# Tail scheduling of the routing pipeline: LayerNorm statistics on the Vector engine and router-logit waits on the Tensor engine

A Trainium2 kernel in raw Bass, reviewed for correctness before it was run.

## The reference

~~~python
import numpy as np
import jax
import jax.numpy as jnp
def _softmax(x, axis=-1):
    return jax.nn.softmax(x, axis=axis)
def _gelu(x):
    return jax.nn.gelu(x, approximate=True)
def _silu(x):
    return jax.nn.silu(x)
def _sigmoid(x):
    return jax.nn.sigmoid(x)
def _layernorm(x, axis=-1, eps=1e-05):
    m = jnp.mean(x, axis=axis, keepdims=True)
    v = jnp.var(x, axis=axis, keepdims=True)
    return (x - m) / jnp.sqrt(v + eps)
def _scatter_add(tgt, idx, src, axis=0):
    return tgt.at[idx].add(src)
def _segment_sum(src, seg, n):
    return jax.ops.segment_sum(src, seg, n)
kernel_name = 'mk_flamingo_gated_d1_seqx_r4_370548'
def setup_inputs(seed: int=0):
    np.random.seed(seed)
    _w = jnp.asarray
    def _rec_inputs():
        import jax
        import jax.numpy as jnp
        _rk = jax.random.key(seed)
        x = -0.0003929 + 0.9999 * jax.random.normal(jax.random.fold_in(_rk, 1), (4, 1024, 256), jnp.float32)
        _lenS = 1024 - jax.random.randint(jax.random.fold_in(_rk, 7), (4,), 0, max(1, 1024 // 4) + 1, jnp.int32)
        _lenS2 = 154 - jax.random.randint(jax.random.fold_in(_rk, 8), (4,), 0, max(1, 154 // 4) + 1, jnp.int32)
        _ctx_1024P = jax.random.normal(jax.random.fold_in(_rk, 11), (4, 16, 256), jnp.float32)
        _ctx_1024c = jax.random.dirichlet(jax.random.fold_in(_rk, 511), 0.3 * jnp.ones((16,), jnp.float32), (4, 154))
        _ctx_1024t = jnp.einsum('bsk,bkd->bsd', _ctx_1024c, _ctx_1024P)
        _ctx_1024t = _ctx_1024t * jax.lax.rsqrt(jnp.mean(jnp.square(_ctx_1024t)) + 1e-12) * 0.953939
        ctx_1024 = 2.81802e-05 + 1.00001 * (_ctx_1024t + 0.3 * jax.random.normal(jax.random.fold_in(_rk, 611), (4, 154, 256), jnp.float32))
        _validS = jnp.arange(1024)[None, :] < _lenS[:, None]
        _validS2 = jnp.arange(154)[None, :] < _lenS2[:, None]
        _causal = jnp.tril(jnp.ones((1024, 1024), dtype=bool))
        mask_BxS2_ik0 = jnp.where(jnp.broadcast_to(_validS2[:, :], (4, 154)), 0, 1).astype(jnp.int32)
        _g = jax.random.normal(jax.random.fold_in(_rk, 9001), (2, 1), jnp.float32)
        _g = jnp.sign(_g) * jnp.maximum(jnp.abs(_g), 1.0) + (_g == 0) * 1.0
        g_xattn = _g[0]
        g_ffn = _g[1]
        return (x, ctx_1024, mask_BxS2_ik0, g_xattn, g_ffn)
    x, ctx_1024, mask_BxS2_ik0, g_xattn, g_ffn = _rec_inputs()
    def _L0_xattn_setup():
        import jax, jax.numpy as jnp
        import numpy as np
        D = 256
        NEG = -1000000000.0
        key = jax.random.key(seed)
        ks = jax.random.split(key, 9)
        B, Lq, Lk, d = (8, 512, 512, D)
        s = 1.0 / np.sqrt(d)
        return {'hm_tokens': jax.random.normal(ks[0], (B, Lq, d), jnp.float32), 'text_tokens': jax.random.normal(ks[1], (B, Lk, d), jnp.float32), 'text_mask': jax.random.randint(ks[2], (B, Lk), 0, 2, jnp.int32), 'Wq': jax.random.normal(ks[3], (d, d), jnp.float32) * s, 'bq': jnp.zeros((d,), jnp.float32), 'Wk': jax.random.normal(ks[4], (d, d), jnp.float32) * s, 'bk': jnp.zeros((d,), jnp.float32), 'Wv': jax.random.normal(ks[5], (d, d), jnp.float32) * s, 'bv': jnp.zeros((d,), jnp.float32)}
    _L0_xattn_all = _L0_xattn_setup()
    _L0_xattn_in = {k: v for k, v in _L0_xattn_all.items() if k in ('Wq', 'bq', 'Wk', 'bk', 'Wv', 'bv')}
    del _L0_xattn_all
    def _L0_ffn_setup():
        import jax, jax.numpy as jnp
        import numpy as np
        B, L, D, E, K, DFF = (2, 512, 256, 8, 2, 1024)
        key = jax.random.key(seed)
        kx, kr, kg, ku, kd = jax.random.split(key, 5)
        scale = 0.02
        return {'x': jax.random.normal(kx, (B, L, D), dtype=jnp.float32), 'Wr': jax.random.normal(kr, (E, D), dtype=jnp.float32) * scale, 'Wg': jax.random.normal(kg, (E, DFF, D), dtype=jnp.float32) * scale, 'Wu': jax.random.normal(ku, (E, DFF, D), dtype=jnp.float32) * scale, 'Wd': jax.random.normal(kd, (E, D, DFF), dtype=jnp.float32) * scale}
    _L0_ffn_all = _L0_ffn_setup()
    _L0_ffn_in = {k: v for k, v in _L0_ffn_all.items() if k in ('Wr', 'Wg', 'Wu', 'Wd')}
    del _L0_ffn_all
    return {'x': x, 'ctx_1024': ctx_1024, 'mask_BxS2_ik0': mask_BxS2_ik0, 'g_xattn': g_xattn, 'g_ffn': g_ffn, 'L0_xattn_Wq': _L0_xattn_in['Wq'], 'L0_xattn_bq': _L0_xattn_in['bq'], 'L0_xattn_Wk': _L0_xattn_in['Wk'], 'L0_xattn_bk': _L0_xattn_in['bk'], 'L0_xattn_Wv': _L0_xattn_in['Wv'], 'L0_xattn_bv': _L0_xattn_in['bv'], 'L0_ffn_Wr': _L0_ffn_in['Wr'], 'L0_ffn_Wg': _L0_ffn_in['Wg'], 'L0_ffn_Wu': _L0_ffn_in['Wu'], 'L0_ffn_Wd': _L0_ffn_in['Wd']}
def reference(x, ctx_1024, mask_BxS2_ik0, g_xattn, g_ffn, L0_xattn_Wq, L0_xattn_bq, L0_xattn_Wk, L0_xattn_bk, L0_xattn_Wv, L0_xattn_bv, L0_ffn_Wr, L0_ffn_Wg, L0_ffn_Wu, L0_ffn_Wd):
    import jax
    import jax.numpy as jnp
    def _L0_xattn_ref(hm_tokens, text_tokens, text_mask, Wq, bq, Wk, bk, Wv, bv):
        import jax, jax.numpy as jnp
        import numpy as np
        D = 256
        NEG = -1000000000.0
        d = hm_tokens.shape[-1]
        Q = hm_tokens @ Wq + bq
        K = text_tokens @ Wk + bk
        V = text_tokens @ Wv + bv
        scores = jnp.einsum('bqd,bkd->bqk', Q, K) / jnp.sqrt(jnp.float32(d))
        scores = jnp.where(text_mask[:, None, :] == 0, jnp.float32(NEG), scores)
        attn = jax.nn.softmax(scores, axis=-1)
        return jnp.einsum('bqk,bkd->bqd', attn, V)
    def _L0_ffn_ref(x, Wr, Wg, Wu, Wd):
        import jax, jax.numpy as jnp
        import numpy as np
        B, L, D, E, K, DFF = (2, 512, 256, 8, 2, 1024)
        Bb, Ll, Dd = x.shape
        T = Bb * Ll
        xt = x.reshape(T, Dd)
        logits = jnp.einsum('td,ed->te', xt, Wr)
        scores = jax.nn.softmax(logits, axis=-1)
        k_scores, k_ids = jax.lax.top_k(scores, K)
        eps = jnp.finfo(x.dtype).eps
        k_w = k_scores / (k_scores.sum(axis=-1, keepdims=True) + eps)
        combine = jnp.sum(jax.nn.one_hot(k_ids, E, dtype=x.dtype) * k_w[..., None], axis=1)
        g = jnp.einsum('td,efd->etf', xt, Wg)
        u = jnp.einsum('td,efd->etf', xt, Wu)
        h = jax.nn.relu(g) * u
        out_e = jnp.einsum('etf,edf->etd', h, Wd)
        out = jnp.einsum('te,etd->td', combine, out_e)
        return out.reshape(Bb, Ll, Dd)
    x = x + jnp.tanh(g_xattn[0]) * _L0_xattn_ref(_layernorm(x, axis=-1), ctx_1024, mask_BxS2_ik0, L0_xattn_Wq, L0_xattn_bq, L0_xattn_Wk, L0_xattn_bk, L0_xattn_Wv, L0_xattn_bv)
    x = x + jnp.tanh(g_ffn[0]) * _L0_ffn_ref(_layernorm(x, axis=-1), L0_ffn_Wr, L0_ffn_Wg, L0_ffn_Wu, L0_ffn_Wd)
    return x
_drawn_inputs = setup_inputs
def setup_inputs(seed=0):
    import zlib
    import numpy as np
    out = dict(_drawn_inputs(seed))
    spreads = {'L0_xattn_bq': (0.0, 0.311), 'L0_xattn_bk': (0.0, 0.8), 'L0_xattn_bv': (0.0, 0.1)}
    factors = {}
    for name, (base, spread) in spreads.items():
        noise = np.random.default_rng([zlib.crc32(name.encode()), seed]).standard_normal(out[name].shape)
        drawn = base * np.exp(spread * noise) if base else spread * noise
        out[name] = jnp.asarray(drawn.astype(out[name].dtype))
    for name, factor in factors.items():
        out[name] = (out[name] * factor).astype(out[name].dtype)
    return out
~~~

## The kernel before

This version passed the check below.

Parts that the change does not touch are left out, as marked.

~~~python
from contextlib import ExitStack
import concourse.bass as bass
from concourse import mybir
ALU = mybir.AluOpType
ACT = mybir.ActivationFunctionType
AX = mybir.AxisListType
F32 = mybir.dt.float32
F32R = mybir.dt.float32r
BF16 = mybir.dt.bfloat16
I32 = mybir.dt.int32
P = 128
NB, S, D = 4, 1024, 256
T = NB * S
LC = 154
CH = LC // 2
KC = D // P
NT = S // P
TQ = NT // 2
E, F = 8, 1024
FC = F // P
Q = 4
FQ = FC // Q
WCOLS = 2 * KC * F + FC * D
PIECE = 1024
PIECES = WCOLS // PIECE
PIECE_AFTER = [slice(0, 1), slice(1, 2), slice(0, 0), slice(2, 3)]
HALVES = 2
B = HALVES * P
MIN_BLOCKS = 3
REGION = T + B
ROW = D + 2 * E
LN_EPS = 1e-5
K_EPS = 2.0 ** -23
SCATTERED = 16 * 2 * TQ
FREE = 1
MASKED = -1e9 * 16.0
BELOW = -1e30
# ... lines 38 to 51 left out
def build(nc, x, ctx_t, w_small, mask, bq, bk, bv, gates, wr_t, w_experts, out):
    rows_dram = nc.dram_tensor("rows_by_expert", [E * REGION, ROW], F32).ap()
    with ExitStack() as whole:
        def sb(name, shape, dt, stack=whole):
            return stack.enter_context(nc.sbuf_tensor(name, shape, dt))
        def sem(name):
            return whole.enter_context(nc.semaphore(name))
        ps = whole.enter_context(nc.psum_tensor("ps", [P, 8, 512], F32))
# ... lines 60 to 220 left out
        x2t_split_hi = sem("x2t_split_hi")
        x2t_split = sem("x2t_split")
        logits_t_ready = sem("logits_t_ready")
        logits_t_read = sem("logits_t_read")
# ... lines 225 to 583 left out
        def _(dve):
# ... lines 585 to 625 left out
                dve.scalar_tensor_tensor(shift[n][:], moments[n][:, :, 0], -1.0, rstd[n][:], ALU.mult, ALU.mult
                                         ).then_inc(rstd_ready[n], 1)
            def normalise(n, b, source, result, ready):
                dve.wait_ge(rstd_ready[n], b + 1)
                for t in range(TQ):
                    last = dve.tensor_scalar(result[:, t, :], source[:, t, :], moments[n][:, t, 0:1],
                                             rstd[n][:, t:t + 1], ALU.subtract, ALU.mult)
                last.then_inc(ready[0], 1)
            def split_turned(b, q, split_hi, lo, hi, rows_of, split):
                dve.wait_ge(split_hi, b * 2 + q + 1)
                dve.tensor_tensor(lo[q][0:rows_of], turned[q][0:rows_of], hi[q][0:rows_of].bitcast(F32),
                                  ALU.subtract).then_inc(split, 1)
            def scores(b, q):
                if q == 0:
                    step.mark(dve.tensor_copy(bias_now[:], bias_all[:, bass.ds(b * LC, LC)]))
                    step.settle()
                dve.wait_ge(scored, b * 2 + q + 1)
                dve.sem_inc(dve_waited)
                for t in range(TQ):
                    last = dve.tensor_tensor_reduce(
                        out=sc[:, q * TQ + t, :], in0=prods[q][:, t // 2, (t % 2) * D:(t % 2) * D + LC],
                        in1=bias_now[:], scale=-float(D) ** -0.5, scalar=3e38, op0=ALU.add, op1=ALU.min,
                        accum_out=neg_max[:, q * TQ + t:q * TQ + t + 1])
                last.then_inc(maxed, 1)
            def scale_attention(b):
                dve.wait_ge(exped, b * 2 + 2)
                step.mark(dve.reciprocal(exp_inv[:], exp_sum[:]))
                step.settle()
                step.mark(dve.tensor_scalar(att_scale[:], exp_inv[:], gate[:, 0:1], None, ALU.mult))
                step.settle()
            def residual(b, q):
                if q == 0:
                    dve.wait_ge(x_res_loaded, b * 16 + 16)
                dve.wait_ge(attended, b * 2 + q + 1)
                for t in range(q * TQ, (q + 1) * TQ):
                    last = dve.scalar_tensor_tensor(
                        x2[:, t, :], prods[q][:, (t % TQ) // 2, (t % 2) * D:(t % 2 + 1) * D],
                        att_scale[:, t:t + 1], x_res[:, t, :], ALU.mult, ALU.add)
                last.then_inc(x2_made, 1)
            def read_logits(b):
                dve.wait_ge(logits_ready, b + 1)
                dve.tensor_reduce(logits[:], logits_ps.rearrange("p t two e -> p t e two"), AX.X, ALU.add
                                  ).then_inc(logits_read, 1)
            def choose_experts(b):
                lg = logits[:]
                fall = falling[:].unsqueeze(1).broadcast_to([P, NT, E])
                dve.wait_ge(logits_read, b + 1)
                step.mark(dve.tensor_reduce(best[:], lg, AX.X, ALU.max))
                step.settle()
                dve.tensor_tensor(below[:], lg, best[:].unsqueeze(2).broadcast_to([P, NT, E]), ALU.subtract
                                  ).then_inc(below_ready, 1)
                dve.wait_ge(below_ready, b + 1)
                def choose(k):
                    step.mark(dve.tensor_reduce(best[:], cand[:], AX.X, ALU.max))
                    step.settle()
                    step.mark(dve.tensor_tensor(chosen[:, k], cand[:],
                                                best[:].unsqueeze(2).broadcast_to([P, NT, E]), ALU.is_equal))
                    step.settle()
                step.mark(dve.tensor_scalar(cand[:], below[:], 0.0, None, ALU.is_ge))
                step.settle()
                step.mark(dve.tensor_tensor(cand[:], cand[:], fall, ALU.mult))
                step.settle()
                choose(0)
                step.mark(dve.scalar_tensor_tensor(place[:].rearrange("p t e -> p (t e)"),
                                                   chosen[:, 0].rearrange("p t e -> p (t e)"), BELOW,
                                                   below[:].rearrange("p t e -> p (t e)"), ALU.mult, ALU.add))
                step.settle()
                dve.tensor_reduce(second[:], place[:], AX.X, ALU.max).then_inc(second_ready, 1)
                dve.wait_ge(second_ready, b + 1)
                step.mark(dve.tensor_tensor(cand[:], place[:], second[:].unsqueeze(2).broadcast_to([P, NT, E]),
                                            ALU.is_ge))
                step.settle()
                step.mark(dve.tensor_tensor(cand[:], cand[:], fall, ALU.mult))
                step.settle()
                choose(1)
                dve.tensor_tensor(picked[:], chosen[:, 0], chosen[:, 1], ALU.add).then_inc(picked_ready, 1)
            def weigh_choice(b):
                dve.wait_ge(route_exped, b + 1)
                step.mark(dve.tensor_reduce(e_sum[:], ex[:], AX.X, ALU.add))
                step.settle()
                step.mark(dve.scalar_tensor_tensor(den[:], e_sum[:], K_EPS, ratio[:], ALU.mult, ALU.add))
                step.settle()
                step.mark(dve.tensor_scalar(den[:], den[:], 1.0, None, ALU.add))
                step.settle()
                step.mark(dve.reciprocal(w_first[:], den[:]))
                step.settle()
                step.mark(dve.tensor_scalar(w_first[:], w_first[:], gate[:, 1:2], None, ALU.mult))
                step.settle()
                step.mark(dve.tensor_tensor(w_second[:], w_first[:], ratio[:], ALU.mult))
                step.settle()
                dve.tensor_tensor(cand[:], chosen[:, 0], w_first[:].unsqueeze(2).broadcast_to([P, NT, E]), ALU.mult)
                step.mark(dve.tensor_tensor(place[:], chosen[:, 1],
                                            w_second[:].unsqueeze(2).broadcast_to([P, NT, E]), ALU.mult))
                step.settle()
            def read_ranks(b):
                dve.wait_ge(ranked, b + 1)
                dve.tensor_tensor(next_slot[:], ranks.rearrange("p (t e) -> p t e", e=E),
                                  region0[:].unsqueeze(1).broadcast_to([P, NT, E]), ALU.add
                                  ).then_inc(ranks_read, 1)
            def find_slots(b):
                dve.wait_ge(rows_free, b + 1)
                row_weights = rows[:, :, D:ROW].rearrange("p t (e two) -> p t e two", two=2)[:, :, :, 0]
                step.mark(dve.tensor_tensor(row_weights, cand[:], place[:], ALU.add))
                step.settle()
                dve.wait_ge(ranks_read, b + 1 + FREE)
                step.mark(dve.tensor_reduce(picked_now[:], picked[:].rearrange("p t e -> p e t"), AX.X, ALU.add))
                step.settle()
                step.mark(dve.tensor_tensor(slot_of[:, 0], chosen[:, 0], next_slot[:], ALU.mult))
                step.mark(dve.tensor_tensor(slot_of[:, 1], chosen[:, 1], next_slot[:], ALU.mult))
                step.mark(dve.tensor_tensor(picked_before[:], picked_before[:], picked_now[:], ALU.add))
                step.settle()
                step.mark(dve.tensor_reduce(slots[:], slot_of[:].rearrange("p k t e -> p (k t) e"), AX.X, ALU.add))
                step.settle()
                dve.tensor_copy(slots_i[:], slots[:]).then_inc(slots_ready, 1)
            def attend_and_route(a, b, l):
                if b is not None:
                    dve.wait_ge(x2_made, b * 2 + 2)
                    for q in range(2):
                        measure(1, q, x2)
                    find_variance(1)
                if a is not None:
                    scores(a, 0)
                if b is not None:
                    newton(1, b)
                    normalise(1, b, x2, xn2, xn2_ready)
                if a is not None:
                    scores(a, 1)
                if b is not None:
                    if l is not None:
                        dve.wait_ge(x_loaded, l * 16 + 16)
                        measure(0, 0, x_ln)
                    for q in range(2):
                        split_turned(b, q, x2t_split_hi, t_lo, t_hi, P, x2t_split)
                    if l is not None:
                        measure(0, 1, x_ln)
                        find_variance(0)
                if a is not None:
                    split_turned(a, 0, pt_split_hi, p_lo, p_hi, CH, pt_split)
                    scale_attention(a)
                if b is not None:
                    read_logits(b)
                    if l is not None:
                        newton(0, l)
                    choose_experts(b)
                if a is not None:
                    split_turned(a, 1, pt_split_hi, p_lo, p_hi, CH, pt_split)
                if l is not None and b is None:
                    dve.wait_ge(x_loaded, l * 16 + 16)
                    for q in range(2):
                        measure(0, q, x_ln)
                    find_variance(0)
                    newton(0, l)
                if b is not None:
                    if a is not None:
                        dve.wait_ge(x2_stored, b * 16 + 16)
                        for q in range(2):
                            dve.wait_ge(xn2_ready[q], b + 1)
                if a is not None:
                    residual(a, 0)
                if b is not None:
                    weigh_choice(b)
                if a is not None:
                    residual(a, 1)
                if b is not None:
                    read_ranks(b)
                if l is not None:
                    for q in range(2):
                        split_turned(l, q, xt_split_hi, t_lo, t_hi, P, xt_split)
                if b is not None:
                    find_slots(b)
            dve.wait_ge(x_loaded, 16)
            for q in range(2):
                measure(0, q, x_ln)
            find_variance(0)
            dve.wait_ge(k_made, 1)
            for m in range(KC):
                for h in range(2):
                    cols = slice(h * 2 * LC, (h + 1) * 2 * LC)
                    last = dve.scalar_tensor_tensor(k_f[:, m, cols], ps[:, 2 * m + h, 0:2 * LC],
                                                    bias_cols[:, 1, m:m + 1], keep[:, cols], ALU.add, ALU.mult)
            last.then_inc(k_masked, 1)
            dve.wait_ge(k_split_hi, 1)
            dve.tensor_tensor(k_lo[:], k_f[:], k_hi[:].bitcast(F32), ALU.subtract).then_inc(k_split, 1)
            step.mark(dve.memset(picked_now[:], 0.0))
            newton(0, 0)
            dve.wait_ge(v_made, 1)
            dve.tensor_tensor(v_f[0:CH, :].rearrange("p (n d) -> p n d", d=D),
                              ps[0:CH, 4:8, :].rearrange("p k (n d) -> p (k n) d", d=D),
                              bv_row[0:CH, :].unsqueeze(1).broadcast_to([CH, 2 * NB, D]), ALU.add
                              ).then_inc(v_biased, 1)
            normalise(0, 0, x_ln, x_ln, xn_ready)
            dve.wait_ge(m_split_hi, 1)
            for m in range(KC):
                cols = slice(m * NB * LC, (m + 1) * NB * LC)
                dve.tensor_tensor(m_lo[:, cols].rearrange("p (h n) -> p h n", h=2),
                                  ps[:, 2 * m:2 * m + 2, 0:2 * LC],
                                  m_hi[:, cols].bitcast(F32).rearrange("p (h n) -> p h n", h=2), ALU.subtract)
            dve.wait_ge(bqk_made, 1)
            dve.tensor_tensor(bias_all[:].rearrange("p (h n) -> p h n", h=2), ps[:, 4:6, 0:2 * LC],
                              masked[:].rearrange("p (h n) -> p h n", h=2), ALU.add).then_inc(m_split, 1)
            for q in range(2):
                split_turned(0, q, xt_split_hi, t_lo, t_hi, P, xt_split)
            dve.wait_ge(v_split_hi, 1)
            dve.tensor_tensor(v_lo[0:CH, :], v_f[0:CH, :], v_hi[0:CH, :].bitcast(F32), ALU.subtract
                              ).then_inc(v_split, 1)
            dve.wait_ge(v_split, 1)
            attend_and_route(0, None, 1)
            with dve.Fori(0, NB - 2) as i:
                step.loop(i, DVE_STEPS)
                attend_and_route(i + 1, i, i + 2)
            step.leave(NB - 2)
            attend_and_route(NB - 1, NB - 2, None)
            attend_and_route(None, NB - 1, None)
            dve.wait_ge(counted, 1)
            dve.tensor_copy(count_row[:], ranks[:, 0:E])
            step.mark(dve.tensor_scalar(blocks_i[:], ranks[:, 0:E], float(B - 1), None, ALU.add))
            step.settle()
            step.mark(dve.tensor_scalar(blocks_i[:], blocks_i[:], B.bit_length() - 1, None,
                                        ALU.logical_shift_right))
            step.settle()
            step.mark(dve.tensor_scalar(block_f[:], blocks_i[:], float(MIN_BLOCKS), None, ALU.max))
            step.settle()
            step.mark(dve.tensor_scalar(last_row[:], block_f[:], -1.0, None, ALU.add))
            step.mark(dve.memset(first_f[:], 0.0))
            step.mark(dve.scalar_tensor_tensor(behind[:], block_f[:], -float(B), ranks[:, 0:E], ALU.mult, ALU.add))
            step.settle()
            step.mark(dve.tensor_scalar(both_row[:], behind[:], float(-P), None, ALU.is_gt))
            for e in range(1, E):
                step.mark(dve.tensor_tensor(first_f[:, e:e + 1], first_f[:, e - 1:e], block_f[:, e - 1:e], ALU.add))
                step.settle()
            dve.tensor_copy(first_row[:], first_f[:]).then_inc(plan_ready, 1)
            dve.wait_ge(plan_ready, 1)
            def piece(e, odd, c):
                cols = slice(c * PIECE, (c + 1) * PIECE)
                dve.wait_ge(w_split_hi, e * PIECES + (c + 1))
                dve.tensor_tensor(w_lo[1 - odd][:, cols], w_raw[:, cols], w_hi[1 - odd][:, cols].bitcast(F32),
                                  ALU.subtract).then_inc(w_split, 1)
            def make_h(q, blk):
                dve.wait_ge(u_copied[q], blk + 1)
                dve.scalar_tensor_tensor(ht[q][:], g_ps[q % 2], 0.0, u_sb[q % 2][:], ALU.max, ALU.mult
                                         ).then_inc(h_made[q], 1)
            def split_h(q, blk):
                dve.wait_ge(h_split_hi[q], blk + 1)
                dve.tensor_tensor(ht_lo[q][:], ht[q][:], ht_hi[q][:].bitcast(F32), ALU.subtract
                                  ).then_inc(h_split[q], 1)
            def split_x(blk):
                dve.wait_ge(bt_split_hi, blk + 1)
                dve.tensor_tensor(xt_lo[:], xt_ps, xt_hi[:].bitcast(F32), ALU.subtract).then_inc(bt_split, 1)
            def weigh_y(blk):
                dve.wait_ge(y_done, blk + 1 + FREE)
                dve.wait_ge(meta_loaded, blk * 16 + 16)
                dve.wait_ge(y_free, blk + FREE)
                for a in range(HALVES):
                    last = dve.tensor_scalar(y_sb[:, a, :], y_ps[:, a], weight_token[:, a, 0:1], None, ALU.mult)
                last.then_inc(y_weighted, 1)
            def one_block(blk, e=None, odd=None, pieces=(), start=False):
                for q in range(Q):
                    if q == Q - 1:
                        split_x(blk + 1)
                    make_h(q, blk)
                    split_h(q, blk)
                    if q == 1 and not start:
                        weigh_y(blk - 1)
                    for c in pieces[PIECE_AFTER[q]]:
                        piece(e, odd, c)
            def expert(e, odd, first=False, last=False):
                n = dve.value_load(last_row[0:1, bass.ds(e, 1)], min_val=MIN_BLOCKS - 1, max_val=T // B - 1)
                b0 = dve.value_load(first_row[0:1, bass.ds(e, 1)], min_val=0 if first else MIN_BLOCKS, max_val=T)
                if last:
                    with dve.Fori(0, n + 1) as j:
                        one_block(b0 + j)
                    weigh_y(b0 + n)
                    return
                one_block(b0, e, odd, range(0, 3), start=first)
                one_block(b0 + 1, e, odd, range(3, 6))
                with dve.Fori(2, n + 1) as j:
                    one_block(b0 + j)
            split_x(0)
            expert(0, 0, first=True)
            with dve.Fori(0, E // 2 - 1) as pair:
                expert(pair * 2 + 1, 1)
                expert(pair * 2 + 2, 0)
            expert(E - 1, 1, last=True)
        @block.tensor
        def _(pe):
            def product(o, lhs, rhs, first, last):
                pe.matmul(o, lhs[0], rhs[0], start=first, stop=False)
                pe.matmul(o, lhs[0], rhs[1], start=False, stop=False)
                return pe.matmul(o, lhs[1], rhs[0], start=False, stop=last)
            wk = [small_w(t, 0) for t in (prep_hi, prep_lo)]
            wv = [small_w(t, 1) for t in (prep_hi, prep_lo)]
            wq = [small_w(t, 2) for t in (prep_hi, prep_lo)]
            ctx = [ctx_hi, ctx_lo]
            kk = [k_hi, k_lo]
            pe.wait_ge(prep_split, 1)
            for m in range(KC):
                for h in range(2):
                    for k in range(KC):
                        last = product(ps[:, 2 * m + h, 0:2 * LC], [w[:, k, m * P:(m + 1) * P] for w in wk],
                                       [c[:, k, h * 2 * LC:(h + 1) * 2 * LC] for c in ctx], k == 0, k == KC - 1)
            last.then_inc(k_made, 1)
            pe.wait_ge(prep_split, 2)
            for n in range(2 * NB):
                for k in range(KC):
                    last = product(ps[0:CH, 4 + n // 2, (n % 2) * D:(n % 2 + 1) * D],
                                   [c[:, k, n * CH:(n + 1) * CH] for c in ctx], [w[:, k, :] for w in wv],
                                   k == 0, k == KC - 1)
            last.then_inc(v_made, 1)
            pe.wait_ge(k_split, 1)
            for m in range(KC):
                for h in range(2):
                    for k in range(KC):
                        last = product(ps[:, 2 * m + h, 0:2 * LC], [w[:, k, m * P:(m + 1) * P] for w in wq],
                                       [t[:, k, h * 2 * LC:(h + 1) * 2 * LC] for t in kk], k == 0, k == KC - 1)
            last.then_inc(m_made, 1)
            pe.wait_ge(v_biased, 1)
            for h in range(2):
                for k in range(KC):
                    last = product(ps[:, 4 + h, 0:2 * LC], [t[:, k, :] for t in (bq_hi, bq_lo)],
                                   [t[:, k, h * 2 * LC:(h + 1) * 2 * LC] for t in kk], k == 0, k == KC - 1)
            last.then_inc(bqk_made, 1)
            pe.wait_ge(m_split, 1)
            pe.wait_ge(consts_made, 1)
            tt = [[t_hi[q], t_lo[q]] for q in range(2)]
            def turn_tokens(b, source, ready, done):
                for q in range(2):
                    pe.wait_ge(ready[q], b + 1)
                    for k in range(KC):
                        for t in range(TQ):
                            last = pe.transpose(turned[q][:, k, t * P:(t + 1) * P],
                                                source[:, q * TQ + t, k * P:(k + 1) * P], ident[:])
                    last.then_inc(done, 1)
            def scores(b):
                for q in range(2):
                    pe.wait_ge(xt_split, b * 2 + q + 1)
                    for t in range(TQ):
                        for k in range(KC):
                            last = product(prods[q][:, t // 2, (t % 2) * D:(t % 2 + 1) * D],
                                           [a[:, k, t * P:(t + 1) * P] for a in tt[q]],
                                           [m[:, bass.ds(b * LC + k * NB * LC, D)] for m in (m_hi, m_lo)],
                                           k == 0, k == KC - 1)
                    last.then_inc(scored, 1)
            def turn_exps(b, q):
                pe.wait_ge(exped, b * 2 + q + 1)
                for c in range(2):
                    for t in range(TQ):
                        last = pe.transpose(turned[q][0:CH, c, t * P:(t + 1) * P],
                                            sc[:, q * TQ + t, c * CH:(c + 1) * CH], ident[:])
                last.then_inc(p_turned, 1)
            def attention(b, q):
                pe.wait_ge(pt_split, b * 2 + q + 1)
                for t in range(TQ):
                    for c in range(2):
                        last = product(prods[q][:, t // 2, (t % 2) * D:(t % 2 + 1) * D],
                                       [a[:, c, t * P:(t + 1) * P] for a in (p_hi[q], p_lo[q])],
                                       [v[:, bass.ds(b * (2 * D) + c * D, D)] for v in (v_hi, v_lo)],
                                       c == 0, c == 1)
                last.then_inc(attended, 1)
            def router_logits(b):
                for q in range(2):
                    for k in range(KC):
                        pe.matmul(logits_t_ps[:, q], wr_pair[:, k].rearrange("p two e -> p (two e)"),
                                  t_hi[q][:, k, :], start=k == 0, stop=False)
                        last = pe.matmul(logits_t_ps[0:E, q], wr_pair[:, k, 0, :], t_lo[q][:, k, :],
                                         start=False, stop=k == KC - 1)
                last.then_inc(logits_t_ready, 1)
            def turn_logits(b):
                pe.wait_ge(logits_t_read, b + 1)
                pe.sem_inc(pe_waited)
                for t in range(NT):
                    last = pe.transpose(logits_ps[:, t].rearrange("p two e -> p (two e)"),
                                        logits_t[:, t // TQ, (t % TQ) * P:(t % TQ + 1) * P],
                                        ident[0:2 * E, 0:2 * E])
                last.then_inc(logits_ready, 1)
            def rank_tokens(b):
                pe.wait_ge(picked_ready, b + 1)
                flat = picked[:].rearrange("p t e -> p (t e)")
                pe.matmul(ranks, earlier[:], flat, start=True, stop=False)
                pe.matmul(ranks.rearrange("p (t e) -> p t e", e=E), ones[:],
                          picked_before[:].unsqueeze(1).broadcast_to([P, NT, E]), start=False, stop=False)
                for back in range(1, NT):
                    last = pe.matmul(ranks[:, back * E:], ones[:], flat[:, 0:(NT - back) * E], start=False,
                                     stop=(back == NT - 1))
                last.then_inc(ranked, 1)
            def attend_and_route(a, b, l):
                if a is not None:
                    if b is not None:
                        pe.wait_ge(ranks_read, b + FREE)
                        pe.wait_ge(x2_made, b * 2 + 2)
                    scores(a)
                if b is not None:
                    turn_tokens(b, xn2, xn2_ready, x2_turned)
                    pe.wait_ge(x2t_split, b * 2 + 1)
                if a is not None:
                    turn_exps(a, 0)
                if b is not None:
                    pe.wait_ge(x2t_split, b * 2 + 2)
                    router_logits(b)
                    turn_logits(b)
                if a is not None:
                    if b is not None:
                        pe.wait_ge(logits_read, b + 1)
                    turn_exps(a, 1)
                    attention(a, 0)
                    attention(a, 1)
                if l is not None:
                    turn_tokens(l, x_ln, xn_ready, x_turned)
                if b is not None:
                    if a is not None:
                        pe.wait_ge(x2_made, b * 2 + 3)
                    else:
                        pe.wait_ge(ranks_read, b + FREE)
                    rank_tokens(b)
            turn_tokens(0, x_ln, xn_ready, x_turned)
            attend_and_route(0, None, 1)
            with pe.Fori(0, NB - 2) as i:
                attend_and_route(i + 1, i, i + 2)
            attend_and_route(NB - 1, NB - 2, None)
            attend_and_route(None, NB - 1, None)
            pe.wait_ge(slots_ready, NB)
            pe.matmul(ranks[:, 0:E], ones[:], picked_before[:], start=True, stop=True).then_inc(counted, 1)
            def gate_up(odd, q, blk):
                pe.wait_ge(h_made[(q + 2) % Q], (blk if q < 2 else blk + 1) + FREE)
                if q == 0:
                    pe.wait_ge(bt_split, blk + 1 + FREE)
                for up, bank in enumerate((g_ps[q % 2], u_ps[q % 2])):
                    for c in range(FQ):
                        for k in range(KC):
                            o = (up * KC + k) * F + (q * FQ + c) * P
                            mm = product(bank[:, c], [w[odd][:, o:o + P] for w in (w_hi, w_lo)],
                                         [xt_hi[:, k, :], xt_lo[:, k, :]], k == 0, k == KC - 1)
                mm.then_inc(gu_done[q], 1)
            def turn_x(blk):
                pe.wait_ge(block_loaded, blk * 16 + 16)
                pe.wait_ge(bt_split, blk + FREE)
                for k in range(KC):
                    for a in range(HALVES):
                        mm = pe.transpose(xt_ps[:, k, a * P:(a + 1) * P], block_rows[:, a, k * P:(k + 1) * P],
                                          ident[:])
                mm.then_inc(block_turned, 1)
            def down_half(odd, q, a, c):
                o = 2 * KC * F + (q * FQ + c) * D
                return product(y_ps[:, a], [t[q][:, c, a * P:(a + 1) * P] for t in (ht_hi, ht_lo)],
                               [w[odd][:, o:o + D] for w in (w_hi, w_lo)],
                               q == 0 and c == 0, q == Q - 1 and c == FQ - 1)
            def down(odd, q, blk, both=None):
                pe.wait_ge(h_split[q], blk + 1 + FREE)
                if q == 0:
                    pe.wait_ge(y_weighted, blk + FREE)
                down_half(odd, q, 0, 0)
                if both is None:
                    for c in range(FQ):
                        down_half(odd, q, 1, c)
                else:
                    with pe.If(both > 0):
                        for c in range(FQ):
                            down_half(odd, q, 1, c)
                mm = down_half(odd, q, 0, 1)
                if q == Q - 1:
                    mm.then_inc(y_done, 1)
            def one_block(before, odd, blk, both_before=None, both=None):
                gate_up(odd, 0, blk)
                if before is not None:
                    down(before, 2, blk - 1, both_before)
                gate_up(odd, 1, blk)
                turn_x(blk + 1)
                if before is not None:
                    down(before, 3, blk - 1, both_before)
                gate_up(odd, 2, blk)
                gate_up(odd, 3, blk)
                down(odd, 0, blk, both)
                down(odd, 1, blk, both)
            def expert(e, odd, first=False):
                n = pe.value_load(last_row[0:1, bass.ds(e, 1)], min_val=MIN_BLOCKS - 1, max_val=T // B - 1)
                b0 = pe.value_load(first_row[0:1, bass.ds(e, 1)], min_val=0 if first else MIN_BLOCKS, max_val=T)
                both_before = None if first else pe.value_load(both_row[0:1, bass.ds(e - 1, 1)], min_val=0, max_val=1)
                if not first:
                    pe.wait_ge(w_split, e * PIECES + FREE)
                one_block(None if first else 1 - odd, odd, b0, both_before)
                with pe.Fori(1, n) as j:
                    one_block(odd, odd, b0 + j)
                both = pe.value_load(both_row[0:1, bass.ds(e, 1)], min_val=0, max_val=1)
                one_block(odd, odd, b0 + n, both=both)
                return b0 + n, both
            pe.wait_ge(plan_ready, 1)
            pe.wait_ge(first_split, 1)
            turn_x(0)
            expert(0, 0, first=True)
            with pe.Fori(0, E // 2 - 1) as pair:
                expert(pair * 2 + 1, 1)
                expert(pair * 2 + 2, 0)
            end, both = expert(E - 1, 1)
            down(1, 2, end, both)
            down(1, 3, end, both)
DVE_STEPS = 64
_INS = ['x', 'ctx_t', 'w_small', 'mask', 'bq', 'bk', 'bv', 'gates', 'wr_t', 'w_experts']
def kernel(x, ctx_1024, mask_BxS2_ik0, g_xattn, g_ffn, L0_xattn_Wq, L0_xattn_bq, L0_xattn_Wk, L0_xattn_bk,
           L0_xattn_Wv, L0_xattn_bv, L0_ffn_Wr, L0_ffn_Wg, L0_ffn_Wu, L0_ffn_Wd):
    import numpy as np
    import concourse.bacc as bacc
    from concourse.bass_utils import run_bass_kernel_spmd
    def by_partition(a):
        a = np.asarray(a)
        return a.reshape(a.shape[0] // P, P, -1).transpose(1, 0, 2)
    def chunks(a):
        return by_partition(a).reshape(P, -1)
    ctx_t = np.asarray(ctx_1024).transpose(2, 0, 1).reshape(D, NB * LC)
    small = [chunks(ctx_t), chunks(L0_xattn_Wk), chunks(L0_xattn_Wv), chunks(np.asarray(L0_xattn_Wq).T)]
    experts = np.empty((E, P, WCOLS), np.float32)
    for e in range(E):
        experts[e] = np.concatenate([chunks(np.asarray(L0_ffn_Wg)[e].T), chunks(np.asarray(L0_ffn_Wu)[e].T),
                                     chunks(np.asarray(L0_ffn_Wd)[e].T)], axis=1)
# ... lines 1138 to 1150 left out
    aps = {k[3:]: nc.dram_tensor(k, v.shape, mybir.dt.from_np(v.dtype), kind="ExternalInput").ap()
           for k, v in arrays.items()}
    out = nc.dram_tensor("out_padded", (T + B, D), F32, kind="ExternalOutput").ap()
# ... lines 1154 to 1157 left out
~~~

## The change

The change shortens the serial tail of the attention-and-routing pipeline. The Vector engine takes the second LayerNorm's statistics of the last batch as soon as that batch's residual is made, so the final routing-only call starts directly at the Newton step. On the Tensor engine the router logits wait for the split of each token half separately, so the first half's products can start while the second half is still being split. The wait that frees the first transpose buffer stays only where the attention transposes follow it.

~~~diff
--- before.py
+++ after.py
@@ -737,13 +737,15 @@
                 step.mark(dve.tensor_reduce(slots[:], slot_of[:].rearrange("p k t e -> p (k t) e"), AX.X, ALU.add))
                 step.settle()
                 dve.tensor_copy(slots_i[:], slots[:]).then_inc(slots_ready, 1)
             def attend_and_route(a, b, l):
-                if b is not None:
+                def second_variance(b):
                     dve.wait_ge(x2_made, b * 2 + 2)
                     for q in range(2):
                         measure(1, q, x2)
                     find_variance(1)
+                if b is not None and a is not None:
+                    second_variance(b)
                 if a is not None:
                     scores(a, 0)
                 if b is not None:
                     newton(1, b)
@@ -785,8 +787,10 @@
                 if b is not None:
                     weigh_choice(b)
                 if a is not None:
                     residual(a, 1)
+                    if l is None:
+                        second_variance(a)
                 if b is not None:
                     read_ranks(b)
                 if l is not None:
                     for q in range(2):
@@ -982,8 +986,9 @@
                                        c == 0, c == 1)
                 last.then_inc(attended, 1)
             def router_logits(b):
                 for q in range(2):
+                    pe.wait_ge(x2t_split, b * 2 + q + 1)
                     for k in range(KC):
                         pe.matmul(logits_t_ps[:, q], wr_pair[:, k].rearrange("p two e -> p (two e)"),
                                   t_hi[q][:, k, :], start=k == 0, stop=False)
                         last = pe.matmul(logits_t_ps[0:E, q], wr_pair[:, k, 0, :], t_lo[q][:, k, :],
@@ -1014,13 +1019,13 @@
                         pe.wait_ge(x2_made, b * 2 + 2)
                     scores(a)
                 if b is not None:
                     turn_tokens(b, xn2, xn2_ready, x2_turned)
-                    pe.wait_ge(x2t_split, b * 2 + 1)
                 if a is not None:
+                    if b is not None:
+                        pe.wait_ge(x2t_split, b * 2 + 1)
                     turn_exps(a, 0)
                 if b is not None:
-                    pe.wait_ge(x2t_split, b * 2 + 2)
                     router_logits(b)
                     turn_logits(b)
                 if a is not None:
                     if b is not None:
~~~

## The check

The check is the build for the chip, then a run in the instruction-level simulator with its race detector on. The run must end, and the outputs must be finite and agree with the reference within bounds. The ways it can end:

A. it passes
B. a data race: two accesses to the same memory (SBUF, PSUM or DRAM) that nothing orders, a PSUM bank conflict among them
C. a semaphore race: a wait that different increments can meet, or an increment or clear that is not ordered with a wait and can change what the wait sees
D. deadlock or hang: instructions wait on each other for ever, whether the build finds the cycle, the simulator stops, or the run times out
E. NaN or inf turns up in an output or on the way
F. wrong values: finite, but they differ from the reference by more than the check allows
G. a read of memory that was never written or still holds another tile's data, or an access out of bounds
H. the build refuses the kernel: no space, an operand or instruction that the hardware rules do not allow, or a check of the builder such as low-precision accumulation
I. the chip stops the program with an error

## The review, before the run

**PSUM under the router logits (least trusted).** `ps` is `[P, 8, 512]`, so there are eight banks.
- `turned[q]` holds KC = 2 rows of TQ*P = 512 fp32, which is two banks for each q.
- `prods[q]` is indexed `t // 2` and `(t % 2) * D`, which is again two banks for each q.
- These are live together, since `scores(a)` fills `prods` and then `turn_tokens(b, xn2, ...)` fills `turned`. All eight banks are taken.
- `logits_t_ps[:, q]` receives 512 columns for each q, so it needs two banks and must overlay one of these buffers. Its definition is not shown.

Candidates for the overlay:
- `turned[0]` is excluded. `turn_exps(a, 0)` fills it just before `router_logits(b)`, and no `pt_split` wait stands between them.
- `prods[0]` appears to hold `ranks`: `rank_tokens` waits for `x2_made` at `b * 2 + 3`, which is `residual(a, 0)`. In the call without `a`, the explicit `ranks_read` wait stands before `rank_tokens` and not before `router_logits`.
- `turned[1]` fits the waits best. `pe.wait_ge(logits_read, b + 1)` stands before `turn_exps(a, 1)`, which writes `turned[1]`; attention alone would not need it so early. The old joint wait `pe.wait_ge(x2t_split, b * 2 + 2)` before `router_logits` is exactly the release of `turned[1]`. `scores` already waits per half, so the joint wait here looks deliberate.

With that overlay, the new loop waits only for `b * 2 + 1` at q = 0 and then writes `logits_t_ps[:, 0]`. That is partitions 0 to 15 of the first bank of `turned[1]`. The second half of the turned tokens is still being read there by the hi split (which signals `x2t_split_hi`) and by `split_turned(b, 1, ...)`. For b = 3 the Tensor engine passes at 7, while the release of `turned[1]` is 8.

In the loop trips `turn_exps(a, 0)` comes between, but `exped` does not imply the Vector engine's second lo split. The write and the reads would be unordered, on one bank and quadrant. The Trainium skill's PSUM page says such cross-engine overlap is a bank collision, and that ordering must be kept by bank and quadrant. If `logits_t_ps` lies in `prods[1]` instead, the change is safe: `x2t_split` at `b * 2 + 1` follows `scores(a, 1)` in Vector order.

**Other Tensor waits.** `turn_exps(a, 0)` still waits for `b * 2 + 1` before overwriting `turned[0]`. `turn_exps(a, 1)` still follows `b * 2 + 2`, now through q = 1. Operands `t_hi[q]` and `t_lo[q]` are covered by the per-half wait. `logits_t_ready` is still incremented once per b.

**Vector statistics.** The calls are (0, None, 1), (1, 0, 2), (2, 1, 3), (3, 2, None) and (None, 3, None).
- Statistics for b = 0, 1, 2 are taken at the start of the three middle calls. Those for b = 3 are taken after `residual(3, 1)`. Each is taken exactly once.
- `second_variance(3)` waits for `x2_made` ≥ 8, which `residual(3, 1)` itself reaches. It cannot block.
- Overwriting `moments[1]` is safe: `xn2_ready[q]` ≥ 3 is waited for both halves before `residual(3, 0)`, so all readers of the old statistics are done.
- `read_ranks(2)` and `find_slots(2)` now fall between the variance and `newton(1, 3)`. Their visible outputs are separate buffers, and the loop already puts other work between those two steps.

**Step counts.** In the `Fori` both a and b are set and l is not None, so the body is unchanged and `DVE_STEPS` holds. After `step.leave` the marks only run in sequence.

**Numerics, shapes, dtypes.** These are unchanged.

Chances: A 0.41, B 0.52, C 0.02, D 0.01, E 0.005, F 0.02, G 0.01, H 0.005, I 0.0.

Forecast: B.

## The result

The version failed with a data race.

~~~text
PsumBankConflict: PSUM bank conflict (core 0): PE WRITE(ps) and the earlier DVE READ(ps) both use PSUM bank 4, partitions 0-31, and nothing orders them: the earlier instruction is DVE instruction #150 and engine PE is only synchronized with DVE instructions through #149. Two engines may not access one 2048-byte PSUM bank within the same 32-partition quadrant at the same time, reads included and whether or not their bytes overlap (here partitions 0-127 on DVE and 0-15 on PE): the bank is one single-ported RAM per partition and the hardware does not arbitrate. On trn2 the NEFF runs to completion and NRT reports TRAINIUM_NC_ERROR_TYPE_PSUM_COLLISION (NRT_EXEC_COMPLETED_WITH_ERR, code 1004), a colliding read can return corrupted data and a colliding Activation or DVE write is mostly dropped; measured for every pairing of a PE write, an Activation read or write and a DVE read or write in one block, clean across quadrants and across banks. Order the two with a semaphore wait, or put them on different banks. (neuron-cc's scheduler fences such pairs, in a pass concourse does not run; Tile serializes the accesses to each PSUM bank.)
Prior Instruction I-1574 : DVE TensorTensor wait:S[x2t_split_hi]>=R[DVE_tmp_1480] out=[dt.float32r@t_lo1_set:[[1024, 128], [1, 1024]]] in=[dt.float32@ps_set+2048:[[4096, 128], [1, 1024]], dt.float32@t_hi1_set:[[1024, 128], [1, 1024]]] op=AluOpType.subtract  update:S[x2t_split]++1
Current Instruction I-2934 :  PE Matmult wait:S[x2t_split]>=R[PE_tmp_2921] out=[dt.float32@ps_set+2048:[[4096, 16], [1, 512]]] in=[dt.float32r@t_hi0_set:[[1024, 128], [1, 512]], dt.float32r@wr_pair_set:[[32, 128], [1, 16]]] start_tensor_calc=True stop_tensor_calc=False tile_size=(128, 32) tile_position=(0, 0) 
~~~

## The repair

A later version passed the same check. Against the failing version:

~~~diff
--- before.py
+++ after.py
@@ -980,20 +980,20 @@
                 pe.wait_ge(pt_split, b * 2 + q + 1)
                 for t in range(TQ):
                     for c in range(2):
                         last = product(prods[q][:, t // 2, (t % 2) * D:(t % 2 + 1) * D],
                                        [a[:, c, t * P:(t + 1) * P] for a in (p_hi[q], p_lo[q])],
                                        [v[:, bass.ds(b * (2 * D) + c * D, D)] for v in (v_hi, v_lo)],
                                        c == 0, c == 1)
                 last.then_inc(attended, 1)
             def router_logits(b):
+                pe.wait_ge(x2t_split, b * 2 + 2)
                 for q in range(2):
-                    pe.wait_ge(x2t_split, b * 2 + q + 1)
                     for k in range(KC):
                         pe.matmul(logits_t_ps[:, q], wr_pair[:, k].rearrange("p two e -> p (two e)"),
                                   t_hi[q][:, k, :], start=k == 0, stop=False)
                         last = pe.matmul(logits_t_ps[0:E, q], wr_pair[:, k, 0, :], t_lo[q][:, k, :],
                                          start=False, stop=k == KC - 1)
                 last.then_inc(logits_t_ready, 1)
             def turn_logits(b):
                 pe.wait_ge(logits_t_read, b + 1)
                 pe.sem_inc(pe_waited)
~~~

## Why

**The fault.** The failing version replaced the joint wait before the router products with one wait per token half, inside the loop of `router_logits`:

`pe.wait_ge(x2t_split, b * 2 + q + 1)`

For q = 0 the Tensor engine may then write `logits_t_ps[:, 0]` once the first half is split (in a call with `a`, once `turn_exps(a, 0)` has been issued too). That wait covers the operands `t_hi[0]` and `t_lo[0]`. It does not cover the destination.

**Where the destination lies.** The tool message settles the layout. Both accesses start at `ps_set+2048`, and a partition of `ps` is `[8, 512]` fp32, so 2048 / 512 is bank 4.
- The earlier access is a Vector subtract with out `t_lo1_set` and ins `ps_set+2048:[[4096, 128], [1, 1024]]` and `t_hi1_set`. It is `split_turned` for q = 1, reading the 1024 columns of `turned[1]` in banks 4 and 5.
- The later access is a matmul with `t_hi0_set` as moving operand, `wr_pair_set` as stationary operand and `start_tensor_calc=True`. It is q = 0, k = 0 of `router_logits`, writing 16 partitions (2 * E) by 512 columns, which is all of bank 4 on those partitions.

So `logits_t_ps[:, 0]` overlays the first bank of `turned[1]`.

**Order of events.** The two calls of `split_turned(b, q, x2t_split_hi, ...)` follow each other on the Vector engine, and each increments `x2t_split` by one. The semaphore reaches 2b + 1 after the first call and 2b + 2 after the second.
- The new wait at q = 0 asks for 2b + 1, so it orders the Tensor engine behind the first call only.
- This fits "DVE instruction #150" against "only synchronized with DVE instructions through #149": the neighbouring instructions fit the second and first split.
- Nothing later restores the order. In a call with `a`, `turn_exps(a, 0)` stands between, but its `exped` wait does not cover the second lo split, as the tool's "nothing orders them" confirms.

Both thresholds in the message are registers, which suits the copy inside `Fori`, where b is a loop value. The trip itself is not counted out here. By the same lines the straight-line calls have the same gap: for b = 3 the engine passes at 7 while bank 4 is released at 8 (not run, since the check stopped at the first conflict).

**The repair.** It deletes the per-half wait and puts `pe.wait_ge(x2t_split, b * 2 + 2)` before the q loop. That value is reached only when `split_turned(b, 1, ...)` has completed. That call itself waits for `x2t_split_hi` at 2b + 2, so the hi split of the second half is done too. The write to bank 4 is therefore ordered behind the readers of `turned[1]`. This cures the hazard and does not merely silence the check. It costs the intended early start of the first half's products, and restores the wait value that the passing version before the change had.

**What has nothing to do with it.** The repair touches only `router_logits`. The move of the second LayerNorm's statistics into `second_variance` stays in the version that passed. So does the shift of the `b * 2 + 1` wait to just before `turn_exps(a, 0)`.

**Not settled.** The definition of `logits_t_ps` is in lines left out, so the reason for the overlay is not shown. Nor is it shown whether the engine that makes the hi split could also have met the write.

## On a chip

Yes, whenever the two accesses overlap in time (this was not run on a chip). The Trainium skill's PSUM page says the hardware does not arbitrate two engines on one bank and quadrant at the same time: the run then ends with a collision error (1004), and a colliding read mostly returns wrong data. By the code, even without a same-cycle collision, the matmul could overwrite partitions 0 to 15 of turned tokens that the Vector engine has yet to read, which would spoil `t_lo[1]` and the router logits of the second half.

## The review in hindsight

The review was right, in cause and in letter. The deciding step was to ask about the destination of the earlier matmul and not only its operands. It counted eight banks, found them all taken by `turned` and `prods`, and concluded that `logits_t_ps` must overlay one of them.

It then used the waits as evidence of the layout. `pe.wait_ge(logits_read, b + 1)` before `turn_exps(a, 1)` and the old joint wait at `b * 2 + 2` both pointed to `turned[1]`. The tool's `ps_set+2048` confirms this. The review also named the reader correctly, `split_turned(b, 1, ...)`, and the bank as the first one of `turned[1]`.

The remaining doubt, that `logits_t_ps` might lie in `prods[1]`, was fair with the definition out of sight. No real flaw stands out.

## What to carry to other kernels

When a wait is split or weakened so that a product can start earlier, check what it protected at the destination as well as at the operands. A joint wait may be the only thing that frees a PSUM bank for reuse. Where all eight banks are in use, work out which buffer the output overlays, and require every earlier read and write of that bank by any other engine to be finished, for any overlapping 32-partition quadrant.
